# A change to a kernel

A Trainium2 kernel in Tile for eight cores. Each change is traced through the code before it is run; then its result is given, and at the end why.

## The reference

~~~python
import numpy as np
import jax
import jax.numpy as jnp
def _softmax(x, axis=-1):
    return jax.nn.softmax(x, axis=axis)
def _gelu(x):
    return jax.nn.gelu(x, approximate=True)
def _silu(x):
    return jax.nn.silu(x)
def _sigmoid(x):
    return jax.nn.sigmoid(x)
def _layernorm(x, axis=-1, eps=1e-05):
    m = jnp.mean(x, axis=axis, keepdims=True)
    v = jnp.var(x, axis=axis, keepdims=True)
    return (x - m) / jnp.sqrt(v + eps)
def _scatter_add(tgt, idx, src, axis=0):
    return tgt.at[idx].add(src)
def _segment_sum(src, seg, n):
    return jax.ops.segment_sum(src, seg, n)
kernel_name = 'mk_recurrent_d1_jaxref_r2_8f5a67'
def setup_float32(seed: int=0):
    np.random.seed(seed)
    _w = jnp.asarray
    def _L0_attn_setup():
        import jax, jax.numpy as jnp
        import numpy as np
        from jax import lax
        B, S, H = (8, 2048, 512)
        key = jax.random.key(0)
        ks = jax.random.split(key, 9)
        x = jax.random.normal(ks[0], (B, S, H), dtype=jnp.float32)
        time_decay = jax.random.normal(ks[1], (H,), dtype=jnp.float32) * 0.01
        time_mix_k = jnp.ones((H,), dtype=jnp.float32) * 0.5
        time_mix_v = jnp.ones((H,), dtype=jnp.float32) * 0.5
        time_mix_r = jnp.ones((H,), dtype=jnp.float32) * 0.5
        sc = 1.0 / np.sqrt(H)
        Wk = jax.random.uniform(ks[2], (H, H), jnp.float32, -sc, sc)
        Wv = jax.random.uniform(ks[3], (H, H), jnp.float32, -sc, sc)
        Wr = jax.random.uniform(ks[4], (H, H), jnp.float32, -sc, sc)
        Wo = jax.random.uniform(ks[5], (H, H), jnp.float32, -sc, sc)
        return {'x': x, 'time_decay': time_decay, 'time_mix_k': time_mix_k, 'time_mix_v': time_mix_v, 'time_mix_r': time_mix_r, 'Wk': Wk, 'Wv': Wv, 'Wr': Wr, 'Wo': Wo}
    _L0_attn_in = _L0_attn_setup()
    def _L0_ffn_setup():
        import jax, jax.numpy as jnp
        import numpy as np
        INT8_MAX = 127.0
        def _absmax_scale(x, axes):
            amax = jnp.max(jnp.abs(x), axis=axes, keepdims=True)
            return jnp.maximum(amax, 1e-12) / INT8_MAX
        key = jax.random.key(0)
        k1, k2 = jax.random.split(key)
        lhs = jax.random.normal(k1, (4, 4096, 512), dtype=jnp.float32)
        rhs = jax.random.normal(k2, (512, 512), dtype=jnp.float32)
        return {'lhs': lhs, 'rhs': rhs}
    _L0_ffn_in = _L0_ffn_setup()
    _d = {'L0_attn_x': _L0_attn_in['x'], 'L0_attn_time_decay': _L0_attn_in['time_decay'], 'L0_attn_time_mix_k': _L0_attn_in['time_mix_k'], 'L0_attn_time_mix_v': _L0_attn_in['time_mix_v'], 'L0_attn_time_mix_r': _L0_attn_in['time_mix_r'], 'L0_attn_Wk': _L0_attn_in['Wk'], 'L0_attn_Wv': _L0_attn_in['Wv'], 'L0_attn_Wr': _L0_attn_in['Wr'], 'L0_attn_Wo': _L0_attn_in['Wo'], 'L0_ffn_rhs': _L0_ffn_in['rhs']}
    _x0 = _d['L0_attn_x']
    _d['L0_attn_x'] = jax.random.normal(jax.random.fold_in(jax.random.key(0), 1), (8, 2048, 512), dtype=_x0.dtype)
    del _x0
    return _d
def reference_float32(L0_attn_x, L0_attn_time_decay, L0_attn_time_mix_k, L0_attn_time_mix_v, L0_attn_time_mix_r, L0_attn_Wk, L0_attn_Wv, L0_attn_Wr, L0_attn_Wo, L0_ffn_rhs):
    def _L0_attn_ref(x, time_decay, time_mix_k, time_mix_v, time_mix_r, Wk, Wv, Wr, Wo):
        import jax, jax.numpy as jnp
        import numpy as np
        from jax import lax
        B, S, H = (8, 2048, 512)
        d = jnp.exp(-jnp.exp(time_decay))
        b, s, h = x.shape
        def step(state, xt):
            new_state = xt + state * d
            return (new_state, state)
        init = jnp.zeros((b, h), dtype=x.dtype)
        _, prev = lax.scan(step, init, jnp.swapaxes(x, 0, 1))
        prev = jnp.swapaxes(prev, 0, 1)
        k_in = x * time_mix_k + prev * (1.0 - time_mix_k)
        v_in = x * time_mix_v + prev * (1.0 - time_mix_v)
        r_in = x * time_mix_r + prev * (1.0 - time_mix_r)
        _k = jnp.einsum('bsh,oh->bso', k_in, Wk)
        v = jnp.einsum('bsh,oh->bso', v_in, Wv)
        r = jax.nn.sigmoid(jnp.einsum('bsh,oh->bso', r_in, Wr))
        out = r * jnp.einsum('bsh,oh->bso', v, Wo)
        return out
    def _L0_ffn_ref(lhs, rhs):
        import jax, jax.numpy as jnp
        import numpy as np
        INT8_MAX = 127.0
        def _absmax_scale(x, axes):
            amax = jnp.max(jnp.abs(x), axis=axes, keepdims=True)
            return jnp.maximum(amax, 1e-12) / INT8_MAX
        lhs_scale = _absmax_scale(lhs, (2,))
        rhs_scale = _absmax_scale(rhs, (0,))
        q_lhs = jnp.clip(jnp.round(lhs / lhs_scale), -INT8_MAX, INT8_MAX).astype(jnp.int8)
        q_rhs = jnp.clip(jnp.round(rhs / rhs_scale), -INT8_MAX, INT8_MAX).astype(jnp.int8)
        acc = jax.lax.dot_general(q_lhs, q_rhs, (((2,), (0,)), ((), ())), preferred_element_type=jnp.int32)
        return acc.astype(jnp.float32) * lhs_scale * rhs_scale
    x = L0_attn_x
    xn = _layernorm(x, axis=-1)
    s = _L0_attn_ref(xn, L0_attn_time_decay, L0_attn_time_mix_k, L0_attn_time_mix_v, L0_attn_time_mix_r, L0_attn_Wk, L0_attn_Wv, L0_attn_Wr, L0_attn_Wo)
    g = _silu(_L0_ffn_ref(xn, L0_ffn_rhs))
    x = x + s * g
    return x
_drawn_inputs = setup_float32
def setup_float32(seed=0):
    import zlib
    import numpy as np
    out = dict(_drawn_inputs(seed))
    spreads = {'L0_attn_time_mix_k': (0.5, 0.2),
     'L0_attn_time_mix_v': (0.5, 0.2),
     'L0_attn_time_mix_r': (0.5, 0.2)}
    factors = {'L0_attn_time_decay': 8.0}
    for name, (base, spread) in spreads.items():
        noise = np.random.default_rng([zlib.crc32(name.encode()), seed]).standard_normal(out[name].shape)
        drawn = base * np.exp(spread * noise) if base else spread * noise
        out[name] = jnp.asarray(drawn.astype(out[name].dtype))
    for name, factor in factors.items():
        out[name] = (out[name] * factor).astype(out[name].dtype)
    return out
def setup_inputs():
    return {k: jnp.asarray(v).astype(jnp.bfloat16) for k, v in setup_float32(0).items()}
def reference(**inputs):
    out = reference_float32(**{k: v.astype(jnp.float32) for k, v in inputs.items()})
    return jax.tree.map(lambda v: v.astype(jnp.bfloat16), out)
~~~

## The kernel

This version passes the check below.

~~~python
from concourse import mybir
import concourse.bass as bass
from concourse.masks import make_identity
from concourse.libnrt import PhysicalAddress
from concourse.replica_groups import get_dma_mask_from_physical, logical_to_physical_core_id
A = mybir.AluOpType
AF = mybir.ActivationFunctionType
AX = mybir.AxisListType
BF, F16, F32 = mybir.dt.bfloat16, mybir.dt.float16, mybir.dt.float32
ET = mybir.EngineType
POOL, SP = ET.Pool, ET.SP
MAGIC = 1536.0
EPS = 2.0 ** -20
GROUPS = [(0, 1)] + [(t, 2) for t in range(1, 13, 2)] + [(13, 1), (14, 1), (15, 1)]
NGR = len(GROUPS)
def input_shard_spec():
    every = ("core_a", "core_b", "hbm")
    return {"L0_attn_x": (every, None, None), "L0_attn_Wr": (every, None), "L0_attn_Wo": (every, None), "L0_ffn_rhs": (None, every)}
def kernel(tc, ins, outs):
    with tc.manual_schedule(engines={ET.PE, ET.DVE, ET.Activation, ET.Pool, ET.SP}):
        body(tc, ins, outs)
def body(tc, ins, outs):
    nc = tc.nc
    V, S, G, T = nc.vector, nc.scalar, nc.gpsimd, nc.tensor
    out = outs[0]
    x_d = ins["L0_attn_x"]
    with tc.sbuf_pool(name="const", bufs=1) as cp, tc.sbuf_pool(name="xp", bufs=1) as xp, \
            tc.sbuf_pool(name="wk", bufs=2) as wk, \
            tc.psum_pool(name="pt", bufs=2) as pt, tc.psum_pool(name="pm", bufs=2) as pm, \
            tc.psum_pool(name="pa", bufs=2) as pa:
        wp = cp
        vec = cp.tile([12, 128], BF, name="vec")
        xs = xp.tile([128, 16, 512], BF, name="xs")
        def load_vec(eng, i, nm):
            eng.dma_start(out=vec[4 * i:4 * i + 4, :], in_=ins[nm][:].rearrange("(b p) -> b p", p=128))
        def load_x(a, b, eng=nc.sync):
            eng.dma_start(out=xs[:, a:b, :], in_=x_d[0, a * 128:b * 128, :].rearrange("(t p) c -> p t c", p=128))
        wv = wp.tile([128, 4, 512], BF, name="wv")
        wo = wp.tile([64, 512], BF, name="wo")
        wr = wp.tile([64, 512], BF, name="wr")
        rh = wp.tile([128, 4, 64], BF, name="rh")
        load_x(0, 1)
        load_vec(S, 2, "L0_attn_time_mix_r")
        load_vec(nc.sync, 1, "L0_attn_time_mix_v")
        load_vec(S, 0, "L0_attn_time_decay")
        nc.sync.dma_start(out=rh[:], in_=ins["L0_ffn_rhs"][:, :].rearrange("(b p) c -> p b c", p=128))
        S.dma_start(out=wr[:], in_=ins["L0_attn_Wr"][:, :])
        nc.sync.dma_start(out=wo[:], in_=ins["L0_attn_Wo"][:, :])
        load_x(1, 3)
        nc.sync.dma_start(out=wv[:], in_=ins["L0_attn_Wv"][:, :].rearrange("(b p) c -> p b c", p=128))
        load_x(3, 5)
        idh = cp.tile([128, 128], F16, name="idh")
        make_identity(nc, idh[:])
        idb = cp.tile([128, 128], BF, name="idb")
        V.tensor_copy(idb[:], idh[:])
        magic = cp.tile([128, 1], F32, name="magic")
        V.memset(magic[:], MAGIC)
        mhalf = cp.tile([128, 2], F32, name="mhalf")
        V.memset(mhalf[:], -0.5)
        zero = wp.tile([128, 512], BF, name="zero")
        V.memset(zero[:], 0.0)
        junk = cp.tile([128, 1], F32, name="junk")
        def warm(n):
            ps = pt.tile([128, 512], F32, name="ps", tag="tq", bufs=1)
            for _ in range(n):
                T.matmul(ps[:], lhsT=zero[:, :128], rhs=zero[:], start=True, stop=True)
        dec = cp.tile([128, 4], F32, name="dec")
        e1 = cp.tile([128, 4], F32, name="e1")
        tm = cp.tile([128, 8], F32, name="tm")
        sm = cp.tile([128, 8], F32, name="sm")
        ta = cp.tile([128, 8], F32, name="ta")
        ti = cp.tile([128, 8], F32, name="ti")
        rho = cp.tile([128, 8], F32, name="rho")
        dcs = [cp.tile([128, 4, 2], F16, name=f"dc{i}") for i in range(2)]
        for dc in dcs:
            G.memset(dc[:], 0.0)
        tah = cp.tile([128, 4], F32, name="tah")
        pv = pt.tile([128, 12], BF, name="pv", tag="tp", bufs=1)
        def cols_t():
            T.transpose(pv[:], vec[:], idb[:12, :12])
            S.activation(e1[:], pv[:, 0:4], AF.Exp)
            S.activation(dec[:], e1[:], AF.Exp, scale=-1.0)
            V.tensor_copy(tm[:], pv[:, 4:12])
        def cols_a():
            G.tensor_tensor(sm[:], tm[:], tm[:], op=A.mult)
            G.tensor_scalar(sm[:], sm[:], EPS * EPS, 2.0 * EPS, op0=A.is_lt, op1=A.mult)
            G.tensor_tensor(ta[:], tm[:], sm[:], op=A.add)
            G.tensor_scalar(tah[:], ta[:, 0:4], 0.5, 0.0, op0=A.mult, op1=A.add)
        def cols_b():
            G.tensor_scalar(rho[:], tm[:], -1.0, 1.0, op0=A.mult, op1=A.add)
            G.tensor_tensor(rho[:], rho[:], ti[:], op=A.mult)
            G.tensor_tensor(rho[:, 0:4], rho[:, 0:4], dec[:], op=A.subtract)
            G.tensor_tensor(rho[:, 4:8], rho[:, 4:8], dec[:], op=A.subtract)
        D = [dict() for _ in range(NGR)]
        def bn_stats(g):
            t0, n = GROUPS[g]
            D[g]["bs"] = [wk.tile([128, 6], F32, name="bs", bufs=4) for _ in range(n)]
            for t in range(n):
                V.bn_stats(D[g]["bs"][t][:], xs[:, t0 + t, :])
        def bn_aggr(g):
            mv = D[g]["mv"] = wk.tile([128, 2, 2], F32, name="mv", bufs=3)
            for t in range(GROUPS[g][1]):
                V.bn_aggr(mv[:, t, :], D[g]["bs"][t][:])
        def bn(g):
            bn_stats(g)
            bn_aggr(g)
        def pow_rstd(g):
            n = GROUPS[g][1]
            d = D[g]
            ve = wk.tile([128, 2], F32, name="ve")
            G.tensor_scalar(ve[:, :n], d["mv"][:, :n, 1], 1.0, 1e-5, op0=A.mult, op1=A.add)
            d["rstd"] = wk.tile([128, 2], F32, name="rstd")
            G.tensor_tensor(d["rstd"][:, :n], ve[:, :n], mhalf[:, :n], op=A.pow)
        def norm(g, eng):
            t0, n = GROUPS[g]
            d = D[g]
            mv = d["mv"]
            if "rstd" not in d:
                pow_rstd(g)
            rstd = d["rstd"]
            xn = d["xn"] = wk.tile([128, 2, 512], F16, name="xn", bufs=3)
            if eng is V:
                for t in range(n):
                    V.tensor_scalar(xn[:, t, :], xs[:, t0 + t, :], mv[:, t, 0:1], rstd[:, t:t + 1], op0=A.subtract, op1=A.mult)
                return
            nm = wk.tile([128, 2], F32, name="nm")
            G.tensor_scalar(nm[:, :n], mv[:, :n, 0], -1.0, 0.0, op0=A.mult, op1=A.add)
            for t in range(n):
                G.tensor_scalar(xn[:, t, :], xs[:, t0 + t, :], nm[:, t:t + 1], rstd[:, t:t + 1], op0=A.add, op1=A.mult)
        def amax(g, between=(lambda: None, lambda: None)):
            n = GROUPS[g][1]
            d = D[g]
            am = wk.tile([128, 2], F32, name="am")
            V.tensor_reduce(am[:, :n], d["xn"][:, :n, :], axis=AX.X, op=A.max, apply_absolute_value=True)
            between[0]()
            ls = d["ls"] = wk.tile([128, 2], F32, name="ls", bufs=4)
            V.tensor_scalar(ls[:, :n], am[:, :n], 1e-12, 1.0 / 127.0, op0=A.max, op1=A.mult)
            between[1]()
            c = d["c"] = wk.tile([128, 2], F32, name="c")
            V.reciprocal(c[:, :n], ls[:, :n])
        def quant(g):
            n = GROUPS[g][1]
            d = D[g]
            q = d["q"] = wk.tile([128, 2, 512], F16, name="q")
            for t in range(n):
                S.activation(q[:, t, :], d["xn"][:, t, :], AF.Identity, bias=magic[:], scale=d["c"][:, t:t + 1])
        def tr(g, src, hbs, ps):
            n = GROUPS[g][1]
            for hb in hbs:
                for t in range(n):
                    T.transpose(ps[:, hb, t * 128:(t + 1) * 128], D[g][src][:, t, hb * 128:(hb + 1) * 128], idh[:])
        def tx(g):
            d = D[g]
            d["tx"] = pt.tile([128, 4, 256], F16, name="ps", tag="tp", bufs=1)
            tr(g, "xn", range(4), d["tx"])
        def scan_init(g):
            d = D[g]
            d["st"] = wk.tile([128, 4, 258], F16, name="st", bufs=3)
            d["vi"] = wk.tile([128, 4, 256], BF, name="vi")
            d["ri"] = wk.tile([128, 4, 256], BF, name="ri")
        def carry(g):
            if g == 0:
                V.memset(D[g]["st"][:, :, 1:2], 0.0)
            else:
                last = D[g - 1]["st"][:, :, 1 + GROUPS[g - 1][1] * 128]
                G.tensor_tensor(dcs[g % 2][:, :, 0], last, dec[:], op=A.mult)
                G.tensor_copy(D[g]["st"][:, :, 1], last)
        def carry_in(g):
            if g:
                tx = D[g]["tx"][:, :, 0:2]
                V.tensor_tensor(tx, tx, dcs[g % 2][:], op=A.add)
        def scan(g, hb):
            d = D[g]
            N = GROUPS[g][1] * 128
            V.tensor_tensor_scan(d["st"][:, hb, 2:2 + N], dec[:, hb:hb + 1].to_broadcast([128, N]), d["tx"][:, hb, :N], 0.0, op0=A.mult, op1=A.add)
        def premix(g, nm, hb, eng):
            d = D[g]
            N = GROUPS[g][1] * 128
            k = {"vi": 0, "ri": 4}[nm]
            o, i, sc = d[nm][:, hb, :N], d["st"][:, hb, 1:1 + N], rho[:, k + hb:k + hb + 1]
            if eng is S:
                S.activation(o, i, AF.Copy, scale=sc)
            else:
                eng.tensor_scalar(o, i, sc, 1.0, op0=A.mult, op1=A.mult)
        def mix(g, nm, eng=V):
            d = D[g]
            N = GROUPS[g][1] * 128
            eng.tensor_tensor(d[nm][:, :, :N], d[nm][:, :, :N], d["st"][:, :, 2:2 + N], op=A.add)
        def tq(g):
            N = GROUPS[g][1] * 128
            d = D[g]
            d["qt"] = wk.tile([128, 4, 256], F16, name="qt")
            ps = pt.tile([128, 4, 256], F16, name="ps", tag="tq", bufs=1)
            tr(g, "q", range(4), ps)
            S.activation(d["qt"][:, :, :N], ps[:, :, :N], AF.Copy, bias=-MAGIC)
        piece = {k: wp.tile([128, 256], BF, name=f"p{k}") for k in "rgq"}
        full = {k: cp.tile([128, 8, 256], BF, name=f"f{k}") for k in "rgq"}
        Wt = {k: full[k][:].rearrange("p r (h o) -> p h r o", h=4) for k in "rgq"}
        ra = wp.tile([64, 1], F32, name="ra")
        rc = wp.tile([64, 1], F32, name="rc")
        rsc = wp.tile([64, 1], F32, name="rsc")
        rq = wp.tile([64, 512], F16, name="rq")
        rd = wp.tile([64, 512], BF, name="rd")
        woT = wp.tile([128, 4, 64], BF, name="woT")
        P = {}
        def blk(k):
            return piece[k][:].rearrange("p (h o) -> p h o", h=4)
        def to_cols(nm, src, pool):
            ps = P[nm] = pool.tile([128, 4, 64], BF, name="mm")
            for hb in range(4):
                T.transpose(ps[:, hb, :], src[:, hb * 128:(hb + 1) * 128], idb[:64, :64])
        def rhs_t():
            ps = P["rh"] = pa.tile([64, 512], BF, name="mm")
            for hb in range(4):
                T.transpose(ps[:, hb * 128:(hb + 1) * 128], rh[:, hb, :], idb[:])
        def bcast(col):
            return col.unsqueeze(2).to_broadcast([128, 4, 64])
        def gmm():
            ps = P["g"] = pm.tile([128, 4, 64], F32, name="mm")
            for hb in range(4):
                for jb in range(4):
                    T.matmul(ps[:, hb, :], lhsT=wv[:, jb, hb * 128:(hb + 1) * 128], rhs=woT[:, jb, :], start=(jb == 0), stop=(jb == 3))
        def mm(g, src, w):
            n = GROUPS[g][1]
            if src == "qt":
                ps = D[g]["acc"] = [pa.tile([128, 512], F32, name="mm") for _ in range(n)]
                outs_ = [p[:] for p in ps]
            else:
                ps = D[g]["mm", src] = pm.tile([128, 2, 512], F32, name="mm")
                outs_ = [ps[:, t, :] for t in range(n)]
            for t in range(n):
                for hb in range(4):
                    T.matmul(outs_[t], lhsT=D[g][src][:, hb, t * 128:(t + 1) * 128], rhs=Wt[w][:, hb], start=(hb == 0), stop=(hb == 3))
        def silu(g):
            d = D[g]
            d["gg"] = []
            for t in range(GROUPS[g][1]):
                gg = wk.tile([128, 512], BF, name="gg", bufs=4)
                d["gg"].append(gg)
                S.activation(gg[:], d["acc"][t][:], AF.Silu, scale=d["ls"][:, t:t + 1])
        def tanh(g):
            d = D[g]
            n = GROUPS[g][1]
            th = d["th"] = wk.tile([128, 2, 512], BF, name="th")
            S.activation(th[:, :n, :], d["mm", "ri"][:, :n, :], AF.Tanh, scale=0.5)
        def epi1(g):
            d = D[g]
            n = GROUPS[g][1]
            t1 = d["t1"] = wk.tile([128, 2, 512], BF, name="t1")
            V.scalar_tensor_tensor(t1[:, :n, :], d["th"][:, :n, :], 1.0, d["mm", "vi"][:, :n, :], op0=A.add, op1=A.mult)
        def epi2(g):
            d = D[g]
            d["u"] = []
            for t in range(GROUPS[g][1]):
                u = wk.tile([128, 512], BF, name="u", bufs=6)
                d["u"].append(u)
                V.tensor_tensor(u[:], d["t1"][:, t, :], d["gg"][t][:], op=A.mult)
        def resid(g, eng):
            t0, n = GROUPS[g]
            o = D[g]["o"] = wk.tile([128, 2, 512], BF, name="o", bufs=3)
            for t in range(n):
                eng.tensor_tensor(o[:, t, :], D[g]["u"][t][:], xs[:, t0 + t, :], op=A.add)
        land = [cp.tile([128, 7, 512], BF, name=f"l{t}") for t in range(16)]
        with tc.collective(replica_groups=[list(range(8))], shared_outs=[t[:] for t in land] + [full[k][:] for k in "rgq"], sems=19) as cc:
            def share(k):
                sem = cc.sems[16 + "rgq".index(k)]
                cc.remote_dma_broadcast_einops(full[k][:], piece[k][:], remote_sem=sem, repeat="R p f -> S p R f")
            def shared(k):
                cc.wait_inc(cc.sems[16 + "rgq".index(k)], 16, acquire=[full[k][:]])
            warm(4)
            bn(0)
            cols_t()
            pow_rstd(0)
            cols_a()
            rhs_t()
            to_cols("r", wr, pm)
            norm(0, V)
            V.tensor_tensor(blk("r"), P["r"][:], bcast(ta[:, 4:8]), op=A.mult)
            V.reciprocal(ti[:], ta[:])
            cols_b()
            share("r")
            tx(0)
            to_cols("o", wo, pa)
            S.copy(woT[:], P["o"][:])
            V.tensor_reduce(ra[:], P["rh"][:], axis=AX.X, op=A.max, apply_absolute_value=True)
            scan_init(0)
            carry(0)
            steps = [lambda: V.tensor_scalar(rsc[:], ra[:], 1e-12, 1.0 / 127.0, op0=A.max, op1=A.mult), lambda: V.reciprocal(rc[:], rsc[:]), lambda: None, lambda: None]
            for hb in range(4):
                scan(0, hb)
                premix(0, "ri", hb, S)
                steps[hb]()
                if hb == 1:
                    S.activation(rq[:], P["rh"][:], AF.Identity, bias=magic[:64], scale=rc[:])
            warm(6)
            V.tensor_scalar(rd[:], rq[:], -MAGIC, rsc[:], op0=A.add, op1=A.mult)
            to_cols("q", rd, pa)
            S.copy(blk("q"), P["q"][:])
            share("q")
            S.activation(junk[:], magic[:], AF.Silu)
            for hb in range(4):
                premix(0, "vi", hb, S)
            load_x(5, 9, S)
            load_x(9, 16, S)
            bn(1)
            pow_rstd(1)
            gmm()
            V.tensor_tensor(blk("g"), P["g"][:], bcast(tah[:]), op=A.mult)
            share("g")
            mix(0, "ri")
            shared("r")
            mm(0, "ri", "r")
            mix(0, "vi")
            norm(1, V)
            amax(0)
            scan_init(1)
            carry(1)
            shared("g")
            def slot(s, fin):
                n1, n2 = s + 1 < NGR, s + 2 < NGR
                if n1:
                    tx(s + 1)
                if s:
                    silu(s - 1)
                quant(s)
                if n2:
                    bn_stats(s + 2)
                if n1:
                    carry_in(s + 1)
                if n2:
                    bn_aggr(s + 2)
                    norm(s + 2, G)
                if n1:
                    for hb in range(2):
                        scan(s + 1, hb)
                        premix(s + 1, "ri", hb, S)
                if s:
                    epi2(s - 1)
                    fin(s - 1)
                    mm(s, "ri", "r")
                tq(s)
                if n1:
                    for hb in range(2, 4):
                        scan(s + 1, hb)
                        premix(s + 1, "ri", hb, S)
                    if n2:
                        scan_init(s + 2)
                        carry(s + 2)
                tanh(s)
                mm(s, "vi", "g")
                if n1:
                    for hb in range(4):
                        premix(s + 1, "vi", hb, S if hb < 2 else G)
                    mix(s + 1, "vi", G)
                    if s:
                        amax(s + 1, (lambda: mix(s + 1, "ri"), lambda: epi1(s)))
                    else:
                        mix(1, "ri")
                        amax(1, (lambda: epi1(0), lambda: None))
                else:
                    epi1(s)
                if not s:
                    shared("q")
                mm(s, "qt", "q")
            def send(k):
                t0, n = GROUPS[k]
                u = D[k]["u"]
                last = k >= NGR - 3
                if last:
                    resid(k, V)
                for arm in tc.SwitchCoreId([POOL, SP], n=128):
                    rank = arm.logical % 8
                    base = arm.logical - rank
                    phys = [logical_to_physical_core_id(base + r, arm.node_id_4) for r in range(8)]
                    dst = PhysicalAddress.from_phys(phys[0] % 128, node_id=arm.node_id_4)
                    masks = {r: get_dma_mask_from_physical(phys[r], phys[0]) for r in range(1, 8)}
                    rows = slice(t0 * 128, (t0 + n) * 128)
                    if rank:
                        for i in range(n):
                            t = t0 + i
                            cc.remote_dma_fused([bass.RemoteDMATransfer(
                                srcs=[u[i][:], xs[:, t, :]], alu_op=1, dma_engine_mask=masks[rank],
                                dsts=[bass.Dst(land[t][:, rank - 1, :], rid=dst.rid, pnc=dst.pnc, write_sem=cc.sems[t].sem)])])
                    else:
                        if k == 0:
                            cc.wait_entry_barrier(synchronizes=[])
                        if not last:
                            resid(k, G)
                        own = lambda: nc.sync.dma_start(out=out[0, rows, :].rearrange("(t p) c -> p t c", p=128), in_=D[k]["o"][:, :n, :])
                        if last:
                            own()
                        for t in range(t0, t0 + n):
                            cc.wait_inc(cc.sems[t], sum(m.bit_count() for m in masks.values()), acquire=[land[t][:]])
                            nc.sync.dma_start(out=out[1:8, t * 128:(t + 1) * 128, :].rearrange("r p c -> p r c"), in_=land[t][:])
                        if not last:
                            own()
            for s in range(NGR):
                slot(s, send)
            silu(NGR - 1)
            epi2(NGR - 1)
            send(NGR - 1)
~~~

## The check

Each version is built for the chip and then run in the instruction-level simulator with its race detector on. The run must end, and the outputs must be finite and agree with the reference within bounds. A version can fail by a data race, a semaphore race, a deadlock, NaN or inf, wrong values, a read of memory that it has not written, or a refusal by the build. The simulator fills memory that was never written with NaN and refuses most reads of bytes that still belong to an earlier tile. Tile gives a tile its slot at its first write; tiles of one tag take their slots in the order in which the code first writes them, while other ready work may be reordered; a deadlock over slots is found when the kernel is built.

## Change 1, to the kernel above

~~~diff
--- before.py
+++ after.py
@@ -36,18 +36,18 @@
         def load_x(a, b, eng=nc.sync):
             eng.dma_start(out=xs[:, a:b, :], in_=x_d[0, a * 128:b * 128, :].rearrange("(t p) c -> p t c", p=128))
         wv = wp.tile([128, 4, 512], BF, name="wv")
-        wo = wp.tile([64, 512], BF, name="wo")
-        wr = wp.tile([64, 512], BF, name="wr")
+        wo = wk.tile([128, 512], BF, name="wo", tag="u", bufs=6)[:64]
+        wr = wk.tile([128, 512], BF, name="wr", tag="u", bufs=6)[:64]
         rh = wp.tile([128, 4, 64], BF, name="rh")
         load_x(0, 1)
-        load_vec(S, 2, "L0_attn_time_mix_r")
+        load_vec(nc.sync, 2, "L0_attn_time_mix_r")
         load_vec(nc.sync, 1, "L0_attn_time_mix_v")
-        load_vec(S, 0, "L0_attn_time_decay")
+        load_vec(nc.sync, 0, "L0_attn_time_decay")
         nc.sync.dma_start(out=rh[:], in_=ins["L0_ffn_rhs"][:, :].rearrange("(b p) c -> p b c", p=128))
-        S.dma_start(out=wr[:], in_=ins["L0_attn_Wr"][:, :])
-        nc.sync.dma_start(out=wo[:], in_=ins["L0_attn_Wo"][:, :])
+        nc.sync.dma_start(out=wr, in_=ins["L0_attn_Wr"][:, :])
+        nc.sync.dma_start(out=wo, in_=ins["L0_attn_Wo"][:, :])
+        nc.sync.dma_start(out=wv[:], in_=ins["L0_attn_Wv"][:, :].rearrange("(b p) c -> p b c", p=128))
         load_x(1, 3)
-        nc.sync.dma_start(out=wv[:], in_=ins["L0_attn_Wv"][:, :].rearrange("(b p) c -> p b c", p=128))
         load_x(3, 5)
         idh = cp.tile([128, 128], F16, name="idh")
         make_identity(nc, idh[:])
@@ -76,21 +76,20 @@
             G.memset(dc[:], 0.0)
         tah = cp.tile([128, 4], F32, name="tah")
         pv = pt.tile([128, 12], BF, name="pv", tag="tp", bufs=1)
-        def cols_t():
+        def cols():
             T.transpose(pv[:], vec[:], idb[:12, :12])
+            V.tensor_copy(tm[:], pv[:, 4:12])
             S.activation(e1[:], pv[:, 0:4], AF.Exp)
             S.activation(dec[:], e1[:], AF.Exp, scale=-1.0)
-            V.tensor_copy(tm[:], pv[:, 4:12])
-        def cols_a():
-            G.tensor_tensor(sm[:], tm[:], tm[:], op=A.mult)
-            G.tensor_scalar(sm[:], sm[:], EPS * EPS, 2.0 * EPS, op0=A.is_lt, op1=A.mult)
-            G.tensor_tensor(ta[:], tm[:], sm[:], op=A.add)
-            G.tensor_scalar(tah[:], ta[:, 0:4], 0.5, 0.0, op0=A.mult, op1=A.add)
-        def cols_b():
-            G.tensor_scalar(rho[:], tm[:], -1.0, 1.0, op0=A.mult, op1=A.add)
-            G.tensor_tensor(rho[:], rho[:], ti[:], op=A.mult)
-            G.tensor_tensor(rho[:, 0:4], rho[:, 0:4], dec[:], op=A.subtract)
-            G.tensor_tensor(rho[:, 4:8], rho[:, 4:8], dec[:], op=A.subtract)
+            V.tensor_tensor(sm[:], tm[:], tm[:], op=A.mult)
+            V.tensor_scalar(sm[:], sm[:], EPS * EPS, 2.0 * EPS, op0=A.is_lt, op1=A.mult)
+            V.tensor_tensor(ta[:], tm[:], sm[:], op=A.add)
+            V.reciprocal(ti[:], ta[:])
+            V.tensor_scalar(rho[:], tm[:], -1.0, 1.0, op0=A.mult, op1=A.add)
+            V.tensor_tensor(rho[:], rho[:], ti[:], op=A.mult)
+            V.tensor_scalar(tah[:], ta[:, 0:4], 0.5, 0.0, op0=A.mult, op1=A.add)
+            V.tensor_tensor(rho[:, 0:4], rho[:, 0:4], dec[:], op=A.subtract)
+            V.tensor_tensor(rho[:, 4:8], rho[:, 4:8], dec[:], op=A.subtract)
         D = [dict() for _ in range(NGR)]
         def bn_stats(g):
             t0, n = GROUPS[g]
@@ -199,8 +198,8 @@
         ra = wp.tile([64, 1], F32, name="ra")
         rc = wp.tile([64, 1], F32, name="rc")
         rsc = wp.tile([64, 1], F32, name="rsc")
-        rq = wp.tile([64, 512], F16, name="rq")
-        rd = wp.tile([64, 512], BF, name="rd")
+        rq = wk.tile([128, 512], F16, name="rq", tag="u", bufs=6)[:64]
+        rd = wk.tile([128, 512], BF, name="rd", tag="u", bufs=6)[:64]
         woT = wp.tile([128, 4, 64], BF, name="woT")
         P = {}
         def blk(k):
@@ -213,8 +212,9 @@
             ps = P["rh"] = pa.tile([64, 512], BF, name="mm")
             for hb in range(4):
                 T.transpose(ps[:, hb * 128:(hb + 1) * 128], rh[:, hb, :], idb[:])
-        def bcast(col):
-            return col.unsqueeze(2).to_broadcast([128, 4, 64])
+        def evac(k, col):
+            for hb in range(4):
+                S.activation(blk(k)[:, hb, :], P[k][:, hb, :], AF.Copy, scale=col[:, hb:hb + 1])
         def gmm():
             ps = P["g"] = pm.tile([128, 4, 64], F32, name="mm")
             for hb in range(4):
@@ -241,7 +241,7 @@
         def tanh(g):
             d = D[g]
             n = GROUPS[g][1]
-            th = d["th"] = wk.tile([128, 2, 512], BF, name="th")
+            th = d["th"] = wk.tile([128, 2, 512], BF, name="th", bufs=1)
             S.activation(th[:, :n, :], d["mm", "ri"][:, :n, :], AF.Tanh, scale=0.5)
         def epi1(g):
             d = D[g]
@@ -252,75 +252,98 @@
             d = D[g]
             d["u"] = []
             for t in range(GROUPS[g][1]):
-                u = wk.tile([128, 512], BF, name="u", bufs=6)
+                u = wk.tile([128, 512], BF, name="u", tag="u", bufs=6)
                 d["u"].append(u)
                 V.tensor_tensor(u[:], d["t1"][:, t, :], d["gg"][t][:], op=A.mult)
         def resid(g, eng):
             t0, n = GROUPS[g]
-            o = D[g]["o"] = wk.tile([128, 2, 512], BF, name="o", bufs=3)
+            o = D[g]["o"] = wk.tile([128, 2, 512], BF, name="o", bufs=2)
             for t in range(n):
                 eng.tensor_tensor(o[:, t, :], D[g]["u"][t][:], xs[:, t0 + t, :], op=A.add)
-        land = [cp.tile([128, 7, 512], BF, name=f"l{t}") for t in range(16)]
+        land = [cp.tile([128, 8 if t < 5 else 7, 512], BF, name=f"l{t}") for t in range(16)]
         with tc.collective(replica_groups=[list(range(8))], shared_outs=[t[:] for t in land] + [full[k][:] for k in "rgq"], sems=19) as cc:
             def share(k):
                 sem = cc.sems[16 + "rgq".index(k)]
                 cc.remote_dma_broadcast_einops(full[k][:], piece[k][:], remote_sem=sem, repeat="R p f -> S p R f")
             def shared(k):
                 cc.wait_inc(cc.sems[16 + "rgq".index(k)], 16, acquire=[full[k][:]])
+            S.activation(junk[:], mhalf[:, :1], AF.Exp)
             warm(4)
             bn(0)
-            cols_t()
+            cols()
             pow_rstd(0)
-            cols_a()
             rhs_t()
             to_cols("r", wr, pm)
             norm(0, V)
-            V.tensor_tensor(blk("r"), P["r"][:], bcast(ta[:, 4:8]), op=A.mult)
-            V.reciprocal(ti[:], ta[:])
-            cols_b()
+            V.tensor_reduce(ra[:], P["rh"][:], axis=AX.X, op=A.max, apply_absolute_value=True)
+            evac("r", ta[:, 4:8])
             share("r")
             tx(0)
             to_cols("o", wo, pa)
             S.copy(woT[:], P["o"][:])
-            V.tensor_reduce(ra[:], P["rh"][:], axis=AX.X, op=A.max, apply_absolute_value=True)
             scan_init(0)
             carry(0)
-            steps = [lambda: V.tensor_scalar(rsc[:], ra[:], 1e-12, 1.0 / 127.0, op0=A.max, op1=A.mult), lambda: V.reciprocal(rc[:], rsc[:]), lambda: None, lambda: None]
-            for hb in range(4):
+            V.tensor_scalar(rsc[:], ra[:], 1e-12, 1.0 / 127.0, op0=A.max, op1=A.mult)
+            scan(0, 0)
+            V.reciprocal(rc[:], rsc[:])
+            S.activation(rq, P["rh"][:], AF.Identity, bias=magic[:64], scale=rc[:])
+            for hb in range(1, 4):
                 scan(0, hb)
+            for hb in range(4):
                 premix(0, "ri", hb, S)
-                steps[hb]()
-                if hb == 1:
-                    S.activation(rq[:], P["rh"][:], AF.Identity, bias=magic[:64], scale=rc[:])
-            warm(6)
-            V.tensor_scalar(rd[:], rq[:], -MAGIC, rsc[:], op0=A.add, op1=A.mult)
+                premix(0, "vi", hb, G)
+            warm(3)
+            gmm()
+            V.tensor_scalar(rd, rq, -MAGIC, rsc[:], op0=A.add, op1=A.mult)
             to_cols("q", rd, pa)
             S.copy(blk("q"), P["q"][:])
             share("q")
-            S.activation(junk[:], magic[:], AF.Silu)
-            for hb in range(4):
-                premix(0, "vi", hb, S)
+            evac("g", tah)
+            bn(1)
+            pow_rstd(1)
+            share("g")
+            S.activation(junk[:], mhalf[:, :1], AF.Silu)
+            mix(0, "ri")
+            mix(0, "vi", G)
+            warm(2)
+            shared("r")
+            mm(0, "ri", "r")
+            warm(4)
+            amax(0)
+            norm(1, V)
+            scan_init(1)
+            carry(1)
+            tx(1)
+            quant(0)
             load_x(5, 9, S)
             load_x(9, 16, S)
-            bn(1)
-            pow_rstd(1)
-            gmm()
-            V.tensor_tensor(blk("g"), P["g"][:], bcast(tah[:]), op=A.mult)
-            share("g")
-            mix(0, "ri")
-            shared("r")
-            mm(0, "ri", "r")
-            mix(0, "vi")
-            norm(1, V)
-            amax(0)
-            scan_init(1)
-            carry(1)
+            bn(2)
+            carry_in(1)
+            norm(2, G)
+            tq(0)
             shared("g")
-            def slot(s, fin):
+            mm(0, "vi", "g")
+            tanh(0)
+            for hb in range(4):
+                scan(1, hb)
+                premix(1, "ri", hb, S)
+            scan_init(2)
+            carry(2)
+            epi1(0)
+            mix(1, "ri")
+            shared("q")
+            mm(0, "qt", "q")
+            silu(0)
+            for hb in range(4):
+                premix(1, "vi", hb, G if hb > 1 else S)
+            mix(1, "vi", G)
+            amax(1, (lambda: epi2(0), lambda: None))
+            warm(3)
+            def slot(s):
                 n1, n2 = s + 1 < NGR, s + 2 < NGR
                 if n1:
                     tx(s + 1)
-                if s:
+                if s > 1:
                     silu(s - 1)
                 quant(s)
                 if n2:
@@ -329,15 +352,16 @@
                     carry_in(s + 1)
                 if n2:
                     bn_aggr(s + 2)
+                if s > 1:
+                    epi2(s - 1)
+                send(s - 1)
+                if n2:
                     norm(s + 2, G)
                 if n1:
                     for hb in range(2):
                         scan(s + 1, hb)
                         premix(s + 1, "ri", hb, S)
-                if s:
-                    epi2(s - 1)
-                    fin(s - 1)
-                    mm(s, "ri", "r")
+                mm(s, "ri", "r")
                 tq(s)
                 if n1:
                     for hb in range(2, 4):
@@ -350,52 +374,49 @@
                 mm(s, "vi", "g")
                 if n1:
                     for hb in range(4):
-                        premix(s + 1, "vi", hb, S if hb < 2 else G)
+                        premix(s + 1, "vi", hb, S if hb < (2 if s < 4 else 3) else G)
                     mix(s + 1, "vi", G)
-                    if s:
-                        amax(s + 1, (lambda: mix(s + 1, "ri"), lambda: epi1(s)))
-                    else:
-                        mix(1, "ri")
-                        amax(1, (lambda: epi1(0), lambda: None))
+                    amax(s + 1, (lambda: mix(s + 1, "ri"), lambda: epi1(s)))
                 else:
                     epi1(s)
-                if not s:
-                    shared("q")
+                store(s - 1)
                 mm(s, "qt", "q")
-            def send(k):
-                t0, n = GROUPS[k]
-                u = D[k]["u"]
-                last = k >= NGR - 3
-                if last:
-                    resid(k, V)
+            def arms():
                 for arm in tc.SwitchCoreId([POOL, SP], n=128):
                     rank = arm.logical % 8
                     base = arm.logical - rank
                     phys = [logical_to_physical_core_id(base + r, arm.node_id_4) for r in range(8)]
                     dst = PhysicalAddress.from_phys(phys[0] % 128, node_id=arm.node_id_4)
-                    masks = {r: get_dma_mask_from_physical(phys[r], phys[0]) for r in range(1, 8)}
-                    rows = slice(t0 * 128, (t0 + n) * 128)
-                    if rank:
-                        for i in range(n):
-                            t = t0 + i
+                    yield rank, dst, [get_dma_mask_from_physical(phys[r], phys[0]) for r in range(8)]
+            def send(k):
+                t0, n = GROUPS[k]
+                r0 = 0 if t0 < 5 else 1
+                for rank, dst, masks in arms():
+                    if rank >= r0:
+                        for t in range(t0, t0 + n):
                             cc.remote_dma_fused([bass.RemoteDMATransfer(
-                                srcs=[u[i][:], xs[:, t, :]], alu_op=1, dma_engine_mask=masks[rank],
-                                dsts=[bass.Dst(land[t][:, rank - 1, :], rid=dst.rid, pnc=dst.pnc, write_sem=cc.sems[t].sem)])])
-                    else:
+                                srcs=[D[k]["u"][t - t0][:], xs[:, t, :]], alu_op=1, dma_engine_mask=masks[rank],
+                                dsts=[bass.Dst(land[t][:, rank - r0, :], rid=dst.rid, pnc=dst.pnc, write_sem=cc.sems[t].sem)])])
+            def store(k):
+                t0, n = GROUPS[k]
+                last = k >= NGR - 3
+                r0 = 0 if t0 < 5 else 1
+                if last:
+                    resid(k, V)
+                for rank, dst, masks in arms():
+                    if rank == 0:
                         if k == 0:
                             cc.wait_entry_barrier(synchronizes=[])
-                        if not last:
+                        if not last and r0:
                             resid(k, G)
-                        own = lambda: nc.sync.dma_start(out=out[0, rows, :].rearrange("(t p) c -> p t c", p=128), in_=D[k]["o"][:, :n, :])
-                        if last:
-                            own()
                         for t in range(t0, t0 + n):
-                            cc.wait_inc(cc.sems[t], sum(m.bit_count() for m in masks.values()), acquire=[land[t][:]])
-                            nc.sync.dma_start(out=out[1:8, t * 128:(t + 1) * 128, :].rearrange("r p c -> p r c"), in_=land[t][:])
-                        if not last:
-                            own()
-            for s in range(NGR):
-                slot(s, send)
+                            cc.wait_inc(cc.sems[t], sum(m.bit_count() for m in masks[r0:]), acquire=[land[t][:]])
+                            nc.sync.dma_start(out=out[r0:8, t * 128:(t + 1) * 128, :].rearrange("r p c -> p r c"), in_=land[t][:])
+                        if r0:
+                            nc.sync.dma_start(out=out[0, t0 * 128:(t0 + n) * 128, :].rearrange("(t p) c -> p t c", p=128), in_=D[k]["o"][:, :n, :])
+            for s in range(1, NGR):
+                slot(s)
             silu(NGR - 1)
             epi2(NGR - 1)
             send(NGR - 1)
+            store(NGR - 1)
~~~

### Trace

1. Diff, in order.
 - `wo`, `wr`, `rq`, `rd` move to pool `wk`, tag "u", 6 slots, as `[:64]` views.
 - Loads move to `nc.sync`; `wv` is loaded before x tiles 1-2.
 - `cols()` merges the column arithmetic onto V.
 - `evac` replaces `bcast` products: four S activations from PSUM.
 - `th` goes to 1 slot, `o` to 2; `land[0..4]` grow to 8 rows.
 - The prologue now carries all of group 0 and part of groups 1 and 2.
 - `slot` runs from s = 1; `send` splits into `send` and `store`. Rank 0 sends to itself for t < 5.

2. Space. Removed: 4 × 1024 (weights) + 2048 (`th`) + 2048 (`o`) = 8192 bytes a partition. Added: 5 × 1024 = 5120. Usage falls by 3072 bytes.

3. Tag "u". First writes run `wr`, `wo`, `rq`, `rd`, u0, u1a, u1b, and so on. The seventh, u1b, takes the slot of `wr`, last read by `to_cols("r", wr, pm)`, far earlier on T. u2a follows `wo`, u2b `rq`, u3a `rd`, all read in the prologue. Are unwritten partitions 64..127 read through the weight views? `idb[:64, :64]`, `magic[:64]`, `rc[:]` keep to 64 rows, and `V.tensor_tensor(u[:], ...)` writes all 128 before a send.

4. `cols`. `tm` is copied from `pv` first; `ta`, `ti`, `rho`, `tah` follow, and `dec` from S precedes the subtractions. Every operand has a writer above its reader. V and S both read `pv`'s bank; Tile orders same-bank pairs of two engines. The scalars `EPS * EPS` and `2.0 * EPS` are unchanged.

5. `evac("r", ta[:, 4:8])`: scale `col[:, hb:hb+1]` is a [128,1] fp32 column, input PSUM, output SBUF. ScalarE reads PSUM and takes per-partition pointer scales by the Trainium skill's ScalarE page. `blk("r")[:, hb, :]` covers 64 columns; four trips fill 256. `evac("g", tah)` indexes the tile itself over 4 columns, and `gmm()` precedes it.

6. PSUM slots.
 - `pm` (2): r, g, ri0, vi0, ri1, vi1. ri0 needs evac r; vi0 needs evac g; ri1 needs tanh(0); vi1 needs epi1(0). All are issued earlier.
 - `pa` (2): rh, o, q, acc0, acc1a, acc1b. q needs the `rq` activation, ahead of which `S.copy(woT[:])` has freed o; acc0 needs rh, freed by the `rq` activation; acc1a needs q; acc1b needs silu(0).
 - "tp" (1): pv, tx0, tx1, tx2. tx1 waits for scan(0,3), tx2 for scan(1,3), both in the prologue.
 - "tq" (1): warm tiles, then tq(0), then `warm(3)`, which needs the `qt` copy on S; T has already passed `mm(0, "qt", "q")`, which needs that same copy.

7. Queue cycles in the prologue.
 - T: warm, pv, rh, r, tx0, o, warm, gmm, q, warm, mm ri0, warm, tx1, tq0, mm vi0, mm qt0, warm.
 - V: ..., scans 0, `rd`, bn1, mix ri0, amax0, norm1, bn2, carry_in1, scans 1, epi1(0), mix ri1, amax1 with epi2(0).
 - S: ..., premix ri0, q copy, evac g, quant0, `tq` copy, tanh0, premix ri1, silu0, premix vi1.
 - G: ..., premix vi0, share q, pow1, share g, mix vi0, carry1, norm2, carry2, premix vi1, mix vi1.
 - carry_in1 needs tx1 (needs norm1, earlier on V) and carry1 (needs scans 0). norm2 needs bn2, before carry_in1. epi1(0) needs tanh0 and vi0, behind tq0 and quant0, which needs only amax0. epi2(0) needs silu0. No back edge appears.

8. Data. bn(2) reads xs tiles 3 and 4, loaded by `load_x(3, 5)`; bn_stats(3) reads tiles 5 and 6, loaded by `load_x(5, 9, S)`. carry(2) reads st1 column 1 + 256 = 257 after all four scans 1. carry_in(2) in slot 1 uses `dcs[0]`, written by carry(2). `D[0]["u"]` exists before send(0). Column 1 of `dcs` stays at its memset zero.

9. Slots. `st` (3): st3 in slot 1 reuses st0, whose readers are premix, mix and carry(1). `xn` (3): xn3 reuses xn0, read by quant0. `th` (1): tanh(s) waits for epi1(s-1), issued in slot s-1. Middle trip s = 5: silu(4), quant(5), epi2(4), send(4), norm(7,G), mm ri5, tanh5, epi1(5), store(4) keep the same direction. Last trip s = 9: no n1, so epi1(9), store(8); afterwards silu, epi2, send, store of 9. Stores cover 0..9 once each.

10. Landing. Groups 0, 1, 2 hold tiles 0..4, so r0 = 0; t0 = 5 gives r0 = 1. Row `rank - r0` spans 0..7 in 8 rows or 0..6 in 7. `out[r0:8]` matches `land[t]`. Wait counts: `masks[r0:]` sums exactly the senders, and each semaphore `cc.sems[t]` has one wait. Row 0 of tiles 0..4 is written only through the self-send; tiles 5..15 through `o`.

11. `o` with 2 slots. `resid` runs for k = 3..6 on G in the rank-0 arm, and 7..9 on V. o9 reuses o7, whose DMA now follows the waits for tiles of group 7. Could that close a cycle across cores? Senders of group 7 depend on the early shares only, and rank 0 sends nothing after group 2, so the wait drains. On other ranks `o` has no reader.

12. Shares. Each core issues r, q, g before its first `shared("r")`; a core never waits for a peer's share ahead of its own broadcasts. Waits on r, g, q stay one per semaphore at 16.

13. Entry barrier. In the old arm, rank 0 called `cc.wait_entry_barrier(synchronizes=[])` and never sent a fused DMA. Now rank 0 sends in send(0) first and calls it in store(0). Does a second wait consume anything? The builder's lines are left out, as is what a mask for `phys[0]` to itself holds; the count uses the same mask as the transfer, so they agree. Arms with empty bodies (rank 0 in send for k ≥ 3, other ranks in store) are also decided by unseen lines. Self-delivery touches only rank 0's own land row, and its acquire covers `land[t][:]` before the output DMA.

14. Weighing. The printed lines show no missing writer, slot cycle or count mismatch. The riskiest new access is rank 0's fused self-write into `land[t][:, 0, :]`, closed by `cc.wait_inc(cc.sems[t], sum(m.bit_count() for m in masks[r0:]), acquire=[land[t][:]])`. What remains is the barrier call and empty arms, which would surface as a hang or refusal. The forecast is a pass.

Verdict before the run: it passes the check (chance of passing: 73 in 100).

### Result

The version passed the check.

## Why change 1 passed

A near version produced NaN or inf:

~~~text
concourse.bass_interp.WorkerFailure: Worker process crashed during simulation: 1 (exit code 1), 2 (exit code 1), 3 (exit code 1), 4 (exit code 1), 5 (exit code 1), 6 (exit code 1), 7 (exit code 1), 8 (exit code 1)
Worker 1 raised bass_rust.NonfiniteError: dt.float32@magic_137_set:[[1, 128], [1, 1]]_acted has 128 nonfinite elements, 100%
(The other workers' errors are in this exception's `raised`, and on stderr.)
~~~

From that version to this one (the hunks that bear on the fault; 9 others are left out):

~~~diff
--- before.py
+++ after.py
@@ -269,5 +268,5 @@
             def shared(k):
                 cc.wait_inc(cc.sems[16 + "rgq".index(k)], 16, acquire=[full[k][:]])
-            S.activation(junk[:], magic[:], AF.Exp)
+            S.activation(junk[:], mhalf[:, :1], AF.Exp)
             warm(4)
             bn(0)
~~~

The fragile place is the added table-warming line `S.activation(junk[:], mhalf[:, :1], AF.Exp)`. Its output `junk` is read by nothing, yet the simulator stopped the near version on the result of this activation, so the input must keep the function finite. `V.memset(mhalf[:], -0.5)` fills that column first, and exp(-0.5) is about 0.61.

The near version had `S.activation(junk[:], magic[:], AF.Exp)`. `V.memset(magic[:], MAGIC)` stores 1536.0, and exp(1536) is far above the largest fp32 number, so all 128 partitions give inf. The message fits: an fp32 value whose name starts with `magic`, carries "acted" and has shape 128 by 1, with 128 nonfinite elements, 100%. It does not name the function. Exp is nonetheless pinned: the kernel before the change ran `S.activation(junk[:], magic[:], AF.Silu)` and passed, since silu(1536) is about 1536, and the other uses of `magic` are as a bias.

The rule that a nonfinite result of an activation stops the run comes from the message and the check. The overflow follows from the code.

For the new self-send, the `land[t]` row counts match `out[r0:8]`, and the announced total over `masks[r0:]` covers exactly the sending ranks. `cc.wait_inc` holds no engine; it makes the output DMA, a later read of `land[t]`, wait.

On a chip. No chip run of this version is shown, and a pass in the simulator leaves that open.

The trace in hindsight. The forecast was right, though no step examined the added Exp on `mhalf`, the line that the near version had wrong. Steps 6, 7 and 10 carry the pass with slots, queues and landing counts, and their numbers recount.

Step 9 is false in its first trip: "issued in slot s-1". For s = 1 there is no slot 0; `epi1(0)` stands in the prologue. The slot still frees. Step 1's "all of group 0" holds only for its computation: `send(0)` and `store(0)` are issued in slot 1.

Step 13 rested on left-out lines: the entry barrier, the mask of `phys[0]` to itself and empty arms. The pass settles those doubts for the simulator only. Steps 11 and 12 treat the declared counts as waits by a core; `cc.wait_inc` by default holds no engine itself but later accesses to the acquired buffers, so their conclusion stands.

To carry over. When a dummy activation is added to load a table early, evaluate the function on the actual constant in its input: a result nobody reads can still stop the check if it overflows.
